# A change to a kernel

A Trainium2 kernel in raw Bass for eight cores. Each change is traced through the code before it is run; then its result is given, and at the end why.

## The inputs

The reference program's inputs, by name, type and shape, before any split over the cores:

~~~text
x: float32 [1, 16, 2048, 2048]
L0_conv_w: float32 [1, 16, 16]
L0_conv_qw1: float32 [1, 2048, 1, 2, 16]
L0_conv_qw2: float32 [1, 2048, 1, 2, 16]
L0_conv_kw1: float32 [1, 2048, 1, 2, 16]
L0_conv_kw2: float32 [1, 2048, 1, 2, 16]
L0_conv_qdd: float32 [1, 2048, 1, 16]
L0_conv_kdd: float32 [1, 2048, 1, 16]
L1_conv_qw1: float32 [1, 2048, 1, 2, 16]
L1_conv_qw2: float32 [1, 2048, 1, 2, 16]
L1_conv_kw1: float32 [1, 2048, 1, 2, 16]
L1_conv_kw2: float32 [1, 2048, 1, 2, 16]
L1_conv_qdd: float32 [1, 2048, 1, 16]
L1_conv_kdd: float32 [1, 2048, 1, 16]
L1_conv_w: float32 [1, 16, 16]
~~~

## The kernel

This version passes the check below. Lines that stand in the diff are not repeated here, as marked.

~~~python
# ... lines 1 to 3 stand in the diff
ALU = mybir.AluOpType
# ... lines 5 to 11 stand in the diff
TB = 128
SB = 2
# ... lines 14 to 355 stand in the diff
    from concourse.bass_utils import run_bass_kernel_spmd
    _, M, T, S = inputs["x"].shape
    E = P // M
    HALVES = T // E // TB
    STRIPS = S // CORES // SB
    arrays = [{} for _ in range(CORES)]
    nc = bacc.Bacc("TRN2", target_bir_lowering=False, num_devices=1)
    def dram(name, every):
        for core, a in enumerate(every):
            arrays[core][name] = a
        return nc.dram_tensor(name, every[0].shape, F32, kind="ExternalInput").ap()
    def layers(part):
        return np.stack([np.asarray(inputs[f"L{l}_conv_{part}"]) for l in range(LAYERS)]).squeeze()
    def own(a):
        return [np.ascontiguousarray(c) for c in a]
    xs = np.asarray(inputs["x"]).reshape(M, E, HALVES, BATCHES, MATS, CORES, STRIPS, SB)
    x = dram("x_tiles", own(xs.transpose(5, 6, 2, 3, 0, 1, 4, 7).reshape(CORES, STRIPS, HALVES, BATCHES, P, MATS, SB)))
    base = dram("base", [np.repeat(layers("w"), E, axis=1)] * CORES)
    def factors(kind):
        first = np.concatenate([layers(kind + "w1"), layers(kind + "dd")[:, :, None]], axis=2)
        second = layers(kind + "w2")
        first = first.transpose(3, 0, 1, 2)
        second = np.broadcast_to(second.reshape(1, *second.shape[:2], RANK * M), (*first.shape[:3], RANK * M))
        return np.concatenate([first, second], axis=3)
    q = factors("q").reshape(M, LAYERS, E, HALVES, PIECES, -1).transpose(1, 3, 4, 0, 2, 5)
    q_factors = dram("q_factors", [np.ascontiguousarray(q).reshape(LAYERS, HALVES, PIECES, P, -1)] * CORES)
    k = factors("k").reshape(M, LAYERS, CORES, STRIPS, PIECES, -1).transpose(2, 1, 3, 4, 0, 5)
    k_factors = dram("k_factors", own(np.repeat(k, E, axis=4)))
    out = nc.dram_tensor("out_tiles", x.shape, F32, kind="ExternalOutput").ap()
    build(nc, x, base, q_factors, k_factors, out)
    r = run_bass_kernel_spmd(nc, arrays, core_ids=list(range(CORES)))
    ys = np.stack([r.results[c]["out_tiles"] for c in range(CORES)])
    ys = ys.reshape(CORES, STRIPS, HALVES, BATCHES, M, E, MATS, SB).transpose(4, 5, 2, 3, 6, 0, 1, 7)
    return np.ascontiguousarray(ys).reshape(1, M, T, S)
~~~

## The check

Each version is built for the chip and then run in the instruction-level simulator with its race detector on. The run must end, and the outputs must be finite and agree with the reference within bounds. A version can fail by a data race, a semaphore race, a deadlock, NaN or inf, wrong values, a read of memory that it has not written, or a refusal by the build. The simulator fills memory that was never written with NaN and refuses most reads of bytes that still belong to an earlier tile.

## Change 1, to the kernel above

~~~diff
--- before.py
+++ after.py
@@ -1,3 +1,4 @@
+import itertools
 from contextlib import ExitStack
 import concourse.bass as bass
 from concourse import mybir
@@ -5,7 +6,9 @@
 ACT = mybir.ActivationFunctionType
 AX = mybir.AxisListType
 F32 = mybir.dt.float32
-P = 128
+P = 64
+FULL = 128
+SIDES = FULL // P
 LAYERS = 2
 RANK = 2
 CORES = 8
@@ -14,342 +17,506 @@
 MATS = TB
 BATCHES = TB // MATS
 PIECES = 1
-SIDE = 128
-PAIRS = SIDE // SB
+ROWS = TB
+HALF = ROWS // SIDES
+PAIRS = 32
+COLS = PAIRS * SB
 GROUP = 8
-GROUPS = SIDE // GROUP
+GROUPS = COLS // GROUP
 GROUP_PAIRS = GROUP // SB
-SLOTS = 4
-ROUND = GROUP * SLOTS
-ROUNDS = SIDE // ROUND
-RINGS = 2
-STAGES = 8
-AHEAD = STAGES - RINGS
+SLOTS = 3
+K_RING = 3
+LAG = 2
+PIECE = 16
 FIRSTS = RANK + 1
-DEPTH = 3
-WARMUPS = 9
-PARTS = 2
-PHASES = (("k", 0), ("q", 0), ("q", 1), ("k", 1))
+DEPTHS = {"dve": 4, "pool": 3}
+WARMUPS = 20
+AHEAD = 5
 def build(nc, x, base, q_factors, k_factors, out):
     STRIPS, HALVES = x.shape[:2]
     M = base.shape[2]
     FACTORS = FIRSTS + RANK * M
     E = P // M
-    BLOCKS = STRIPS // PAIRS
-    TILES = [(h, bl) for h in range(HALVES) for bl in range(BLOCKS)]
-    STEPS = [(tile, p, r) for tile in range(len(TILES)) for p in range(len(PHASES)) for r in range(ROUNDS)]
-    assert x.shape[2] == 1 and TB == SIDE
-    def table_of(step):
-        tile, p, r = STEPS[step]
-        kind, layer = PHASES[p]
-        return kind, layer, TILES[tile][kind == "k"], r
-    first_step = {}
-    for step in range(len(STEPS)):
-        first_step.setdefault(table_of(step), step)
-    fresh = [step for step in range(len(STEPS)) if first_step[table_of(step)] == step]
-    again = [step for step in range(len(STEPS)) if step not in fresh]
-    whole, early, late = range(ROUND), range(ROUND // 2), range(ROUND // 2, ROUND)
-    dve_steps = (1, 3)
-    items = {"dve": [(0, early)] + [(step, whole) for step in dve_steps]}
-    items["pool"] = [(0, late)] + [(step, whole) for step in fresh if step and step not in dve_steps]
+    SHARES = FULL // M
+    BANDS = HALVES // SIDES
+    ACROSS = STRIPS // PAIRS
+    BLOCKS = [(band, across) for band in range(BANDS) for across in range(ACROSS)]
+    N = len(BLOCKS)
+    BLOCK_SHARES = COLS // PIECE
+    assert x.shape[2] == 1 and GROUPS * GROUP == HALF and SIDES * GROUP == PIECE
+    SEQ = []
+    for n in range(N + 1):
+        for c in range(GROUPS):
+            SEQ += [("k0", n, c)] * (n < N) + [("k1", n - 1, c)] * (n > 0)
+        for g in range((GROUPS + LAG) * (n < N)):
+            SEQ += [("q0", n, g)] * (g < GROUPS) + [("q1", n, g - LAG)] * (g >= LAG)
+    AT = {group: i for i, group in enumerate(SEQ)}
+    LEAVES_BY = {"k0": "act", "q1": "act", "q0": "dve", "k1": "dve"}
+    LEFT = {b: {group: i for i, group in enumerate(g for g in SEQ if LEAVES_BY[g[0]] == b)} for b in ("act", "dve")}
+    LAYER = {"k0": 0, "q0": 0, "q1": 1, "k1": 1}
+    def chunk(kind, n, c):
+        return c if (n % 2 == 0) == (kind == "k0") else GROUPS - 1 - c
+    def in_order(n):
+        return [chunk("k0", n, c) for c in range(GROUPS)]
+    rows = lambda band, layer: [("rows", (band, layer, g)) for g in range(GROUPS)]
+    first_rows = rows(0, 0)
+    items = {
+        "dve": [("piece", (0, 0)), *first_rows[:5], ("piece", (1, 0)), *first_rows[5:]],
+        "pool": rows(0, 1) + [("piece", (0, 1)), ("piece", (1, 1))] + [
+            ("rows", (1, layer, g)) for g in range(GROUPS) for layer in range(LAYERS)],
+    }
+    KEPT = {(0, 1): 0, (1, 1): 1}
     with ExitStack() as ctx:
         def sb(name, shape):
             return ctx.enter_context(nc.sbuf_tensor(name, shape, F32))
         def sem(name):
             return ctx.enter_context(nc.semaphore(name))
-        tiles_sb = [sb(f"tile{h}", [P, PAIRS, SIDE, SB]) for h in range(2)]
-        ring = sb("ring", [P, RINGS, ROUND, M, E])
-        table = sb("table", [P, STAGES, ROUND, M])
-        ident = sb("ident", [P, P])
-        same_e = sb("same_e", [P, E])
-        same_m = sb("same_m", [P, M])
-        base_sb = sb("base_sb", [P, LAYERS, M])
-        warm = sb("warm", [P, 1])
-        factors = {b: sb(f"{b}_factors", [P, DEPTH, ROUND, FACTORS]) for b in items}
-        diags = {b: sb(f"{b}_diag", [P, ROUND, M]) for b in items}
-        tables = nc.dram_tensor("tables", [len(fresh), P, ROUND, M], F32).ap()
-        prod = ctx.enter_context(nc.psum_tensor("prod", [P, SLOTS, GROUP, P], F32))
+        x_tile = sb("x_tile", [FULL, 2, PAIRS, ROWS, SB])
+        y_tile = sb("y_tile", [FULL, PAIRS + GROUP_PAIRS, ROWS, SB])
+        q_mats = sb("q_mats", [FULL, LAYERS, GROUPS, SIDES, GROUP, M, E])
+        k_mats = sb("k_mats", [FULL, LAYERS, K_RING, GROUP, M, E])
+        q_table = sb("q_table", [FULL, LAYERS, GROUPS, PIECE, M])
+        k_table = sb("k_table", [FULL, LAYERS, COLS, M])
+        same_e = sb("same_e", [FULL, E])
+        same_m = sb("same_m", [FULL, M])
+        same_m_of_piece = sb("same_m_of_piece", [FULL, M])
+        base_sb = sb("base_sb", [FULL, LAYERS, M])
+        pool_factors = sb("pool_factors", [FULL, DEPTHS["pool"], PIECE, FACTORS])
+        pool_diag = sb("pool_diag", [FULL, PIECE, M])
+        columns = nc.dram_tensor("columns", [LAYERS, 2, M, SHARES, PIECE * M], F32).ap()
+        prod = ctx.enter_context(nc.psum_tensor("prod", [FULL, SLOTS, SIDES, GROUP * HALF], F32))
+        mask = ctx.enter_context(nc.psum_tensor("mask", [FULL, E], F32))
+        idle = ctx.enter_context(nc.psum_tensor("idle", [FULL, 2 * PIECE * M], F32))
+        LENT = GROUPS // 2
+        room = x_tile[:, 1, :LENT * GROUP_PAIRS, :, :].rearrange("p a t w -> p (a t w)")
+        sizes = [FULL, BLOCK_SHARES * FULL, 1, PIECE * M, 2 * PIECE * M] + [PIECE * FACTORS] * DEPTHS["dve"]
+        ends = list(itertools.accumulate(sizes))
+        ident, to_all, warm, dve_diag, pieces, *dve_factors = [room[:, end - size:end] for size, end in zip(sizes, ends)]
+        to_all = to_all.rearrange("p (s n) -> p s n", n=FULL)
+        pieces = pieces.rearrange("p (i r n) -> p i r n", i=2, n=M)
+        diags = {"dve": dve_diag.rearrange("p (r n) -> p r n", n=M), "pool": pool_diag[:, :, :]}
+        factors = {"dve": [f.rearrange("p (r f) -> p r f", f=FACTORS) for f in dve_factors],
+                   "pool": [pool_factors[:, i, :, :] for i in range(DEPTHS["pool"])]}
+        half_table = PIECE * M
+        lent_slot = prod[:, SLOTS - 1, 0, :]
+        sent_to = [idle[:, :half_table], idle[:, half_table:], lent_slot[:, :half_table], lent_slot[:, half_table:]]
         base_loaded = sem("base_loaded")
         x_loaded = [sem(f"x_loaded{c}") for c in range(GROUPS)]
         stored = [sem(f"stored{c}") for c in range(GROUPS)]
-        factors_loaded = {b: [sem(f"{b}_factors_loaded{i}") for i in range(DEPTH)] for b in items}
+        factors_loaded = {b: [sem(f"{b}_factors_loaded{i}") for i in range(DEPTHS[b])] for b in items}
         ident_zero = sem("ident_zero")
         ident_ready = sem("ident_ready")
         masks_ready = sem("masks_ready")
         base_ready = sem("base_ready")
         warmed = sem("warmed")
+        to_all_ready = sem("to_all_ready")
+        sent = sem("sent")
+        sent_copied = sem("sent_copied")
         multiplied_out = {b: sem(f"{b}_multiplied_out") for b in items}
         summed = {b: sem(f"{b}_summed") for b in items}
         built = {b: sem(f"{b}_built") for b in items}
-        saved = [sem(f"saved{i}") for i in range(STAGES)]
-        reloaded = [sem(f"reloaded{i}") for i in range(STAGES)]
-        filled = {b: [sem(f"{b}_filled{i}") for i in range(RINGS)] for b in ("dve", "act")}
-        first_filled = {b: sem(f"{b}_first_filled") for b in filled}
+        saved = {what: sem(f"saved{what[0]}{what[1]}") for what in ((0, 0), (1, 0), (0, 1), (1, 1))}
+        k_loaded = [sem(f"k_loaded{i}") for i in range(LAYERS)]
+        k_filled = [[sem(f"k{i}_filled{s}") for s in range(K_RING)] for i in range(LAYERS)]
+        q_filled = [sem(f"q_filled{i}") for i in range(LAYERS)]
         multiplied = sem("multiplied")
-        act_evac = sem("act_evac")
-        dve_evac = sem("dve_evac")
-        part_multiplied = sem("part_multiplied")
-        part_added = sem("part_added")
-        def group(tile, p, b):
-            return (tile * len(PHASES) + p) * GROUPS + b
-        def evacuated(tile, p, b):
-            return (act_evac, dve_evac)[p % 2], (tile * 2 + p // 2) * GROUPS + b + 1
-        own_es = {"dve": range(E // 2), "act": range(E // 2, E)}
-        def wait_filled(eng, step):
-            for b in ("dve", "act"):
-                eng.wait_ge(filled[b][step % RINGS], step // RINGS + 1)
-        def built_by(step, those):
-            b = "dve" if (step, those) in items["dve"] else "pool"
-            return built[b], items[b].index((step, those)) + 1
-        def slot_count(some, step):
-            return sum(s % STAGES == step % STAGES and s <= step for s in some)
-        def saved_by(step):
-            return saved[step % STAGES], slot_count(fresh, step) * 16
+        left = {b: sem(f"left_by_{b}") for b in ("act", "dve")}
+        def done(kind, n, g):
+            return multiplied, AT[kind, n, g] + 1
+        def evacuated(kind, n, g):
+            b = LEAVES_BY[kind]
+            return left[b], LEFT[b][kind, n, g] + 1
+        def built_by(kind, what):
+            b = next(b for b in items if (kind, what) in items[b])
+            return built[b], items[b].index((kind, what)) + 1
+        def factor_dmas(b, i):
+            kind, what = items[b][i]
+            return SHARES if kind == "piece" else (1, SIDES)[what[1]]
+        def factors_there(b, i):
+            slot = i % DEPTHS[b]
+            return factors_loaded[b][slot], sum(factor_dmas(b, o) for o in range(slot, i + 1, DEPTHS[b])) * 16
+        def load_factors(eng, b, i, shares=range(SHARES)):
+            kind, what = items[b][i]
+            if i >= DEPTHS[b]:
+                eng.wait_ge(built[b], i - DEPTHS[b] + 1)
+            there, loaded = factors[b][i % DEPTHS[b]], factors_loaded[b][i % DEPTHS[b]]
+            if kind == "piece":
+                layer, half = what
+                for share in shares:
+                    first = (half * SHARES + share) * PIECE // SB
+                    some = k_factors[layer, first:first + PIECE // SB, 0, :, :].rearrange("a (m e) f -> e m a f", e=E)
+                    eng.dma_start(there[share * M:(share + 1) * M, :, :].rearrange("p (a w) f -> p a (w f)", w=SB),
+                                  some[0]).then_inc(loaded, 16)
+                return
+            band, layer, g = what
+            some = q_factors[layer, band * SIDES:(band + 1) * SIDES, 0].rearrange("h p (b r) -> h p b r", b=SIDES)
+            some = some[:, :, :, g * GROUP * FACTORS:(g + 1) * GROUP * FACTORS]
+            if layer == 0:
+                eng.dma_start(there.rearrange("p (b r) f -> p b (r f)", b=SIDES), some.rearrange("h p b r -> (h p) b r")
+                              ).then_inc(loaded, 16)
+                return
+            for b in range(SIDES):
+                eng.dma_start(there[b * P:(b + 1) * P, :, :].rearrange("p (h r) f -> p h (r f)", h=SIDES),
+                              some[:, :, b, :].rearrange("h p r -> p h r")).then_inc(loaded, 16)
         def make(eng, b, i):
-            step, those = items[b][i]
-            kind, layer = table_of(step)[:2]
-            count = len(those)
-            sums = sum(2 if table_of(o)[0] == "q" else 1 for o, _ in items[b][:i])
-            entries, diag = table[:, step % STAGES, those.start:those.stop, :], diags[b][:, :count, :]
-            factor = factors[b][:, i % DEPTH, :count, :]
-            first = factor[:, :, :RANK].rearrange("p r (f o) -> p r f o", o=1).broadcast_to([P, count, RANK, M])
-            of_diag = factor[:, :, RANK:FIRSTS].broadcast_to([P, count, M])
+            kind, what = items[b][i]
+            sums = i + sum(o == "rows" for o, _ in items[b][:i])
+            diag, factor = diags[b], factors[b][i % DEPTHS[b]]
+            first = factor[:, :, :RANK].rearrange("p r (f o) -> p r f o", o=1).broadcast_to([FULL, PIECE, RANK, M])
+            of_diag = factor[:, :, RANK:FIRSTS].broadcast_to([FULL, PIECE, M])
             second = factor[:, :, FIRSTS:].rearrange("p r (f n) -> p r f n", f=RANK)
-            eng.wait_ge(factors_loaded[b][i % DEPTH], (i // DEPTH + 1) * 16)
+            same = same_m_of_piece if kind == "piece" else same_m
+            def all_rows(a):
+                return a.rearrange("p (o n) -> p o n", o=1).broadcast_to([FULL, PIECE, M])
+            eng.wait_ge(*factors_there(b, i))
             if i:
                 eng.wait_ge(built[b], i)
-            eng.tensor_tensor(diag, same_m[:, :].rearrange("p (o n) -> p o n", o=1).broadcast_to([P, count, M]),
-                              of_diag, ALU.mult).then_inc(multiplied_out[b], 1)
+            eng.tensor_tensor(diag, all_rows(same[:, :]), of_diag, ALU.mult).then_inc(multiplied_out[b], 1)
             eng.tensor_tensor(second, second, first, ALU.mult).then_inc(multiplied_out[b], 1)
-            if kind == "q":
+            if kind == "rows":
+                band, layer, g = what
+                entries = q_table[:, layer, g, :, :]
                 eng.wait_ge(base_ready, 1)
                 eng.wait_ge(multiplied_out[b], i * 2 + 1)
-                eng.tensor_tensor(diag, diag, base_sb[:, layer, :].rearrange("p (o n) -> p o n", o=1).broadcast_to(
-                    [P, count, M]), ALU.add).then_inc(summed[b], 1)
+                eng.tensor_tensor(diag, diag, all_rows(base_sb[:, layer, :]), ALU.add).then_inc(summed[b], 1)
                 sums += 1
-            if step >= STAGES:
-                wait_filled(eng, step - STAGES)
-                if step - STAGES in fresh:
-                    eng.wait_ge(*saved_by(step - STAGES))
+                if band:
+                    eng.wait_ge(q_filled[layer], g + 1)
+                    for piece, kept in KEPT.items():
+                        if (layer, g) == (0, kept):
+                            eng.wait_ge(saved[piece], 16)
+            elif what in KEPT:
+                entries = q_table[:, 0, KEPT[what], :, :]
+                eng.wait_ge(q_filled[0], KEPT[what] + 1)
+            else:
+                entries = pieces[:, what[0], :, :]
             eng.wait_ge(multiplied_out[b], i * 2 + 2)
             eng.tensor_tensor(entries, second[:, :, 0, :], second[:, :, 1, :], ALU.add).then_inc(summed[b], 1)
             eng.wait_ge(summed[b], sums + 1)
             eng.tensor_tensor(entries, entries, diag, ALU.add).then_inc(built[b], 1)
-        def ready_to_spread(eng, step, those):
-            if step >= RINGS:
-                tile, p, r = STEPS[step - RINGS]
-                eng.wait_ge(multiplied, group(tile, p, r * SLOTS + SLOTS - 1) + 1)
-            if step in fresh:
-                eng.wait_ge(*built_by(step, those))
+        def number(n, c):
+            return n * GROUPS + c
+        def k_filled_for(layer, n, c):
+            i = number(n, c)
+            return k_filled[layer][i % K_RING], i // K_RING + 1
+        def k_ready(eng, layer, n, c):
+            i = number(n, c)
+            if i >= K_RING:
+                eng.wait_ge(*done(("k0", "k1")[layer], *divmod(i - K_RING, GROUPS)))
+            if layer == 0 and n == 0:
+                eng.wait_ge(sent, BLOCK_SHARES)
+                if c >= GROUPS // 2:
+                    eng.wait_ge(sent_copied, 1)
             else:
-                eng.wait_ge(reloaded[step % STAGES], slot_count(again, step) * 16)
-        def to_spread(step, those, e):
-            return (ring[:, step % RINGS, those.start:those.stop, :, e],
-                    table[:, step % STAGES, those.start:those.stop, :])
-        def tile_of(tile, p, b):
-            kind, layer = PHASES[p]
-            buf = tiles_sb[(tile + 1 - layer) % 2]
-            if kind == "k":
-                return buf[:, b * GROUP_PAIRS:(b + 1) * GROUP_PAIRS, :, :]
-            return buf[:, :, b * GROUP:(b + 1) * GROUP, :]
-        def products(p, b):
-            v = prod[:, b % SLOTS, :, :]
-            if PHASES[p][0] == "k":
-                return v.rearrange("p (a w) t -> p a t w", w=SB)
-            return v.rearrange("p t (a w) -> p a t w", w=SB)
-        part_pairs = GROUP_PAIRS // PARTS
-        def in_parts(tile, p, b):
-            return group(tile, p, b) >= group(len(TILES), 0, 0) - SLOTS
-        def parts_of(b):
-            first = (b - (GROUPS - SLOTS)) * PARTS + 1
-            return [(first + i, slice(i * part_pairs, (i + 1) * part_pairs)) for i in range(PARTS)]
+                eng.wait_ge(k_loaded[layer], (n + layer) * SIDES * 16)
+        def k_source(layer, n, c):
+            at = chunk(("k0", "k1")[layer], n, c)
+            if layer == 0 and n == 0 and c < GROUPS // 2:
+                return idle[:, :].rearrange("p (r n) -> p r n", n=M)[:, at * GROUP:(at + 1) * GROUP, :]
+            return k_table[:, layer, at * GROUP:(at + 1) * GROUP, :]
+        def k_target(layer, n, c):
+            return k_mats[:, layer, number(n, c) % K_RING, :, :, :]
+        def q_ready(eng, band, layer, g):
+            eng.wait_ge(*built_by("rows", (band, layer, g)))
+            if band:
+                eng.wait_ge(*done(("q0", "q1")[layer], band * ACROSS - 1, g))
+        def q_target(layer, g):
+            return q_mats[:, layer, g, :, :, :, :].rearrange("p b r n e -> p (b r) n e")
+        def spread_all(eng, target, source, of_e, count):
+            shape = [FULL, count, M, E]
+            return eng.tensor_tensor(target, source.rearrange("p j (n o) -> p j n o", o=1).broadcast_to(shape),
+                                     of_e[:, :].rearrange("p (a b e) -> p a b e", a=1, b=1).broadcast_to(shape), ALU.mult)
+        def strips(of, n, at):
+            band, across = BLOCKS[n]
+            first = across * PAIRS + at * GROUP_PAIRS
+            return of[first:first + GROUP_PAIRS, band * SIDES:(band + 1) * SIDES, 0, :, :, :].rearrange(
+                "k h p t w -> (h p) k t w")
+        def x_chunk(n, at):
+            return x_tile[:, n % 2, at * GROUP_PAIRS:(at + 1) * GROUP_PAIRS, :, :]
+        def y_first(n):
+            return n % 2 * GROUP_PAIRS
+        def y_chunk(n, at):
+            first = y_first(n) + at * GROUP_PAIRS
+            return y_tile[:, first:first + GROUP_PAIRS, :, :]
+        def targets(kind, n, g):
+            slot = AT[kind, n, g] % SLOTS
+            if kind in ("k0", "k1"):
+                there = (y_chunk, x_chunk)[LAYER[kind]](n, chunk(kind, n, g))
+                return [(there, prod[:, slot, :, :].rearrange("p a (r k w) -> p k (a r) w", k=GROUP_PAIRS, w=SB))]
+            there = (y_tile[:, y_first(n):y_first(n) + PAIRS, :, :], x_tile[:, n % 2, :, :, :])[LAYER[kind]]
+            return [(there[:, :, a * HALF + g * GROUP:a * HALF + (g + 1) * GROUP, :],
+                     prod[:, slot, a, :].rearrange("p (r k w) -> p k r w", r=GROUP, w=SB)) for a in range(SIDES)]
         block = ctx.enter_context(nc.Block())
         @block.sync
         def _(sp):
-            def strips(of, tile, those):
-                h, bl = TILES[tile]
-                first = bl * PAIRS
-                return of[first + those.start:first + those.stop, h, 0, :, :, :].rearrange("a p t w -> p a t w")
-            def load_x(tile, c):
-                those = slice(c * GROUP_PAIRS, (c + 1) * GROUP_PAIRS)
-                sp.dma_start(tiles_sb[tile % 2][:, those, :, :], strips(x, tile, those)).then_inc(x_loaded[c], 16)
-            def store(tile, c):
-                first = c * GROUP_PAIRS
-                if not in_parts(tile, 3, c):
-                    sp.wait_ge(*evacuated(tile, 3, c))
-                    sp.dma_start(strips(out, tile, slice(first, first + GROUP_PAIRS)), tile_of(tile, 3, c)
-                                 ).then_inc(stored[c], 16)
-                    return
-                for n, part in parts_of(c):
-                    sp.wait_ge(part_added, n)
-                    sp.dma_start(strips(out, tile, slice(first + part.start, first + part.stop)),
-                                 tile_of(tile, 3, c)[:, part, :, :]).then_inc(stored[c], 16)
-            def load_factors(b, i):
-                step, those = items[b][i]
-                kind, layer, which, r = table_of(step)
-                if i >= DEPTH:
-                    sp.wait_ge(built[b], i - DEPTH + 1)
-                dst = factors[b][:, i % DEPTH, :len(those), :].rearrange("p r f -> p (r f)")
-                first = r * ROUND + those.start
-                if kind == "q":
-                    src = q_factors[layer, which, 0][:, first * FACTORS:(first + len(those)) * FACTORS]
-                else:
-                    first = (which * SIDE + first) // SB
-                    src = k_factors[layer, first:first + len(those) // SB, 0, :, :].rearrange("a p f -> p a f")
-                    dst = dst.rearrange("p (a f) -> p a f", f=SB * FACTORS)
-                sp.dma_start(dst, src).then_inc(factors_loaded[b][i % DEPTH], 16)
-            def save(step):
-                for those in (early, late) if step == 0 else (whole,):
-                    sp.wait_ge(*built_by(step, those))
-                sp.dma_start(tables[fresh.index(step)], table[:, step % STAGES, :, :]
-                             ).then_inc(saved[step % STAGES], 16)
-            def reload(step):
-                wait_filled(sp, step - STAGES)
-                if step - STAGES in fresh:
-                    sp.wait_ge(*saved_by(step - STAGES))
-                origin = first_step[table_of(step)]
-                sp.wait_ge(*saved_by(origin))
-                sp.dma_start(table[:, step % STAGES, :, :], tables[fresh.index(origin)]
-                             ).then_inc(reloaded[step % STAGES], 16)
-            load_factors("dve", 0)
-            load_factors("pool", 0)
+            def load_x(n, at):
+                if n >= 2:
+                    sp.wait_ge(stored[at], (n - 1) * 16)
+                elif n == 1 and at < LENT:
+                    sp.wait_ge(built["dve"], len(items["dve"]))
+                    sp.wait_ge(saved[0, 0], 16)
+                    sp.wait_ge(saved[1, 0], 16)
+                sp.dma_start(x_chunk(n, at), strips(x, n, at)).then_inc(x_loaded[at], 16)
+            def store(n, c):
+                at = chunk("k1", n, c)
+                sp.wait_ge(*evacuated("k1", n, c))
+                sp.dma_start(strips(out, n, at), x_chunk(n, at)).then_inc(stored[at], 16)
+            def save(what):
+                layer, half = what
+                sp.wait_ge(*built_by("piece", what))
+                source = q_table[:, 0, KEPT[what], :, :] if what in KEPT else pieces[:, layer, :, :]
+                sp.dma_start(columns[layer, half].rearrange("m s f -> s m f"), source.rearrange("p r n -> p (r n)")
+                             ).then_inc(saved[what], 16)
+            def load_columns(layer, n):
+                if n:
+                    for c in range(GROUPS - K_RING, GROUPS):
+                        sp.wait_ge(*k_filled_for(layer, n - 1, c))
+                half, part = divmod(BLOCKS[n][1], 2)
+                sp.wait_ge(saved[layer, half], 16)
+                some = columns[layer, half, :, part * BLOCK_SHARES:(part + 1) * BLOCK_SHARES, :].rearrange("m s f -> m (s f)")
+                for i in range(SIDES):
+                    sp.dma_start(k_table[i * P:(i + 1) * P, layer, :, :].rearrange("p r n -> p (r n)"),
+                                 some.rearrange("m (o f) -> m o f", o=1).broadcast_to([M, E, COLS * M])
+                                 ).then_inc(k_loaded[layer], 16)
+            load_factors(sp, "dve", 0, range(SHARES // 2))
             load_x(0, 0)
-            load_factors("dve", 1)
             load_x(0, 1)
-            load_factors("pool", 1)
+            load_factors(sp, "pool", 0)
+            for i in range(SIDES):
+                sp.dma_start(base_sb[i * P:(i + 1) * P, :, :], base.rearrange("l p n -> p l n")).then_inc(base_loaded, 16)
+            load_factors(sp, "dve", 1)
             load_x(0, 2)
-            sp.dma_start(base_sb[:, :, :], base.rearrange("l p n -> p l n")).then_inc(base_loaded, 16)
             load_x(0, 3)
-            load_factors("dve", 2)
-            load_x(0, 4)
-            load_factors("pool", 2)
-            for c in range(5, 9):
-                load_x(0, c)
-            load_factors("pool", 3)
-            for c in range(9, GROUPS):
-                load_x(0, c)
-            for step, (tile, p, r) in enumerate(STEPS):
-                if step in fresh:
-                    save(step)
-                later = step + AHEAD
-                if later in again:
-                    reload(later)
-                elif (later, whole) in items["pool"] and items["pool"].index((later, whole)) > DEPTH:
-                    load_factors("pool", items["pool"].index((later, whole)))
-                if p == 3:
-                    for c in range(r * SLOTS, (r + 1) * SLOTS):
-                        if tile + 1 < len(TILES):
-                            sp.wait_ge(multiplied, group(tile, p, c) + 1)
-                            load_x(tile + 1, c)
-                        store(tile, c)
+            load_factors(sp, "pool", 1)
+            load_factors(sp, "dve", 2)
+            for at in range(4, GROUPS):
+                sp.wait_ge(x_loaded[at - 4], 16)
+                load_x(0, at)
+                if at == 5:
+                    load_factors(sp, "dve", 3)
+                    load_factors(sp, "pool", 2)
+            save((0, 0))
+            for i in range(4, 9):
+                load_factors(sp, "dve", i)
+                load_factors(sp, "pool", i - 1)
+            load_columns(0, 1)
+            for at in in_order(1)[:GROUPS - LENT]:
+                load_x(1, at)
+            save((1, 0))
+            load_columns(1, 0)
+            for at in in_order(1)[GROUPS - LENT:]:
+                load_x(1, at)
+            next_factors = iter(range(8, len(items["pool"])))
+            def more_factors(count):
+                for i in itertools.islice(next_factors, count):
+                    load_factors(sp, "pool", i)
+            more_factors(3)
+            for n in range(1, N + 1):
+                for c in range(GROUPS):
+                    store(n - 1, c)
+                    if n > 1 and c % 4 == 3:
+                        more_factors(1)
+                if n == 1:
+                    save((0, 1))
+                    save((1, 1))
+                if n + 1 < N:
+                    load_columns(0, n + 1)
+                if n < N:
+                    load_columns(1, n)
+                    for i, at in enumerate(in_order(n + 1) * (n + 1 < N)):
+                        load_x(n + 1, at)
+                        if i % 2:
+                            more_factors(1)
             for c in range(GROUPS):
-                sp.wait_ge(stored[c], (len(TILES) + (PARTS - 1) * in_parts(len(TILES) - 1, 3, c)) * 16)
+                sp.wait_ge(stored[c], N * 16)
         @block.gpsimd
         def _(pool):
+            def k_spread(n, c):
+                k_ready(pool, 0, n, c)
+                spread_all(pool, k_target(0, n, c), k_source(0, n, c), same_e, GROUP).then_inc(k_filled_for(0, n, c)[0], 1)
+            def q_spread(g):
+                q_ready(pool, 1, 1, g)
+                if g:
+                    pool.wait_ge(q_filled[1], GROUPS + g)
+                spread_all(pool, q_target(1, g), q_table[:, 1, g, :, :], same_e, PIECE).then_inc(q_filled[1], 1)
             pool.memset(ident[:, :], 0.0).then_inc(ident_zero, 1)
             pool.wait_ge(ident_zero, 1)
             pool.affine_select(out=ident[:, :], in_=ident[:, :], compare_op=ALU.not_equal, fill=1.0,
-                               base=0, pattern=[[-1, P]], channel_multiplier=1).then_inc(ident_ready, 1)
-            pool.wait_ge(masks_ready, 2)
-            for i in range(len(items["pool"])):
-                make(pool, "pool", i)
+                               base=0, pattern=[[-1, FULL]], channel_multiplier=1).then_inc(ident_ready, 1)
+            pool.wait_ge(masks_ready, 4)
+            next_item = iter(range(len(items["pool"])))
+            def build_more(count):
+                for i in itertools.islice(next_item, count):
+                    make(pool, "pool", i)
+            build_more(GROUPS)
+            for n in range(1, N):
+                k_spread(n, 0)
+                k_spread(n, 2)
+                if n == BANDS * ACROSS // 2:
+                    q_spread(1)
+                    q_spread(3)
+                build_more(1 if n == 1 else 2)
+                k_spread(n, 4)
+                k_spread(n, 6)
+                if n == BANDS * ACROSS // 2:
+                    q_spread(5)
+                    q_spread(7)
+                build_more(1 if n == 1 else 0)
+                build_more(4)
         @block.vector
         def _(dve):
-            def spread(step, those, es):
-                ready_to_spread(dve, step, those)
-                for e in es:
-                    dst, src = to_spread(step, those, e)
-                    last = dve.tensor_scalar(dst, src, same_e[:, e:e + 1], None, ALU.mult)
-                last.then_inc(first_filled["dve"] if those == early else filled["dve"][step % RINGS], 1)
-            def evacuate(tile, p, b):
-                there = tile_of(tile, p, b)
-                if in_parts(tile, p, b):
-                    for n, part in parts_of(b):
-                        dve.wait_ge(part_multiplied, n)
-                        dve.tensor_tensor(there[:, part, :, :], products(p, b)[:, part, :, :], there[:, part, :, :],
-                                          ALU.add).then_inc(part_added, 1)
-                    return
-                dve.wait_ge(multiplied, group(tile, p, b) + 1)
-                dve.tensor_tensor(there, products(p, b), there, ALU.add).then_inc(dve_evac, 1)
+            def k_spread(layer, n, c):
+                k_ready(dve, layer, n, c)
+                of_e = same_e if layer == 0 and c < GROUPS // 2 else mask
+                spread_all(dve, k_target(layer, n, c), k_source(layer, n, c), of_e, GROUP
+                           ).then_inc(k_filled_for(layer, n, c)[0], 1)
+            def q_spread(band, g):
+                q_ready(dve, band, 0, g)
+                spread_all(dve, q_target(0, g), q_table[:, 0, g, :, :], mask, PIECE).then_inc(q_filled[0], 1)
+            def add(kind, n, g):
+                if g == 0:
+                    dve.wait_ge(*evacuated({"q0": "k0", "k1": "q1"}[kind], n, GROUPS - 1))
+                dve.wait_ge(*done(kind, n, g))
+                for there, some in targets(kind, n, g):
+                    last = dve.tensor_tensor(there, some, there, ALU.add)
+                last.then_inc(left["dve"], 1)
             dve.wait_ge(ident_ready, 1)
-            dve.tensor_reduce(same_m[:, :], ident[:, :].rearrange("p (m e) -> p m e", e=E), AX.X, ALU.add
+            dve.tensor_reduce(same_m[:, :], ident[:, :].rearrange("p (i m e) -> p m i e", i=SIDES, e=E), AX.XY, ALU.add
                               ).then_inc(masks_ready, 1)
             dve.tensor_reduce(same_e[:, :], ident[:, :].rearrange("p (m e) -> p e m", e=E), AX.X, ALU.add
                               ).then_inc(masks_ready, 1)
-            dve.wait_ge(masks_ready, 2)
+            dve.tensor_reduce(mask[:, :], ident[:, :].rearrange("p (m e) -> p e m", e=E), AX.X, ALU.add
+                              ).then_inc(masks_ready, 1)
+            dve.tensor_reduce(same_m_of_piece[:, :], ident[:, :].rearrange("p (s m) -> p m s", m=M), AX.X, ALU.add
+                              ).then_inc(masks_ready, 1)
+            dve.wait_ge(masks_ready, 4)
+            for i in range(SIDES):
+                some = ident[:, :BLOCK_SHARES * M].rearrange("p (s m o) -> p s m o", m=M, o=1)
+                dve.tensor_copy(to_all[:, :, i * P:(i + 1) * P].rearrange("p s (m e) -> p s m e", e=E),
+                                some.broadcast_to([FULL, BLOCK_SHARES, M, E])).then_inc(to_all_ready, 1)
             make(dve, "dve", 0)
-            spread(0, early, own_es["dve"])
-            spread(0, late, own_es["dve"])
-            for step, (tile, p, r) in enumerate(STEPS):
-                if step + 1 in dve_steps:
-                    make(dve, "dve", dve_steps.index(step + 1) + 1)
-                if step + 1 < len(STEPS):
-                    spread(step + 1, whole, own_es["dve"])
-                if step == 0:
-                    dve.wait_ge(base_loaded, 16)
-                    dve.tensor_tensor(base_sb[:, :, :], base_sb[:, :, :],
-                                      same_m[:, :].rearrange("p (o n) -> p o n", o=1).broadcast_to([P, LAYERS, M]),
-                                      ALU.add).then_inc(base_ready, 1)
-                if p % 2:
-                    if r == 0:
-                        dve.wait_ge(*evacuated(tile, p - 1, GROUPS - 1))
-                    for s in range(SLOTS):
-                        evacuate(tile, p, r * SLOTS + s)
+            for c in range(K_RING):
+                k_spread(0, 0, c)
+            dve.wait_ge(base_loaded, SIDES * 16)
+            dve.tensor_tensor(base_sb[:, :, :], base_sb[:, :, :],
+                              same_m[:, :].rearrange("p (o n) -> p o n", o=1).broadcast_to([FULL, LAYERS, M]),
+                              ALU.add).then_inc(base_ready, 1)
+            make(dve, "dve", 1)
+            k_spread(0, 0, 3)
+            k_spread(0, 0, 4)
+            make(dve, "dve", 2)
+            k_spread(0, 0, 5)
+            k_spread(0, 0, 6)
+            q_spread(0, 0)
+            make(dve, "dve", 3)
+            k_spread(0, 0, 7)
+            q_spread(0, 1)
+            q_spread(0, 2)
+            for g in range(3, 5):
+                make(dve, "dve", g + 1)
+                q_spread(0, g)
+            for n in range(N + 1):
+                if n:
+                    for c in range(GROUPS):
+                        add("k1", n - 1, c)
+                        if c + K_RING < GROUPS:
+                            k_spread(1, n - 1, c + K_RING)
+                if n == N:
+                    break
+                for g in range(GROUPS):
+                    add("q0", n, g)
+                    if n == 0 and g < 4:
+                        make(dve, "dve", 6 + g)
+                        if g:
+                            q_spread(0, 4 + g)
+                    if n == ACROSS - 1:
+                        q_spread(1, g)
+                    if 4 < g:
+                        k_spread(1, n, g - 5)
         @block.scalar
         def _(act):
-            def spread(step, those, es):
-                ready_to_spread(act, step, those)
-                for e in es:
-                    dst, src = to_spread(step, those, e)
-                    last = act.activation(dst, src, ACT.Copy, scale=same_e[:, e:e + 1])
-                last.then_inc(first_filled["act"] if those == early else filled["act"][step % RINGS], 1)
-            def evacuate(tile, p, b):
-                if p == 0 and tile:
-                    act.wait_ge(stored[b], tile * 16)
-                act.wait_ge(multiplied, group(tile, p, b) + 1)
-                act.activation(tile_of(tile, p, b), products(p, b), ACT.Copy).then_inc(act_evac, 1)
-            act.wait_ge(masks_ready, 2)
+            def spread(target, source):
+                for e in range(E):
+                    last = act.activation(target[:, :, :, e], source, ACT.Copy, scale=same_e[:, e:e + 1])
+                return last
+            def k_spread(n, c):
+                k_ready(act, 0, n, c)
+                spread(k_target(0, n, c), k_source(0, n, c)).then_inc(k_filled_for(0, n, c)[0], 1)
+            def q_spread(band, g):
+                q_ready(act, band, 1, g)
+                if band:
+                    act.wait_ge(q_filled[1], band * GROUPS + g)
+                spread(q_target(1, g), q_table[:, 1, g, :, :]).then_inc(q_filled[1], 1)
+            def copy(kind, n, g):
+                act.wait_ge(*done(kind, n, g))
+                for there, some in targets(kind, n, g):
+                    last = act.activation(there, some, ACT.Copy)
+                last.then_inc(left["act"], 1)
+            load_factors(act, "dve", 0, range(SHARES // 2, SHARES))
+            act.wait_ge(masks_ready, 4)
             act.activation(warm[:, :], same_e[:, :1], ACT.Copy).then_inc(warmed, 1)
             act.wait_ge(warmed, 1)
-            spread(0, early, own_es["act"])
-            spread(0, late, own_es["act"])
-            for step, (tile, p, r) in enumerate(STEPS):
-                if step + 1 < len(STEPS):
-                    spread(step + 1, whole, own_es["act"])
-                if p % 2 == 0:
-                    for s in range(SLOTS):
-                        evacuate(tile, p, r * SLOTS + s)
+            act.wait_ge(sent, BLOCK_SHARES)
+            act.activation(k_table[:, 0, COLS // 2:, :].rearrange("p r n -> p (r n)"), lent_slot, ACT.Copy
+                           ).then_inc(sent_copied, 1)
+            for n in range(N):
+                for c in range(GROUPS):
+                    copy("k0", n, c)
+                    if n == 0 and c % 2:
+                        q_spread(0, c // 2)
+                    if n and c % 2 == 0 and c + K_RING < GROUPS:
+                        k_spread(n, c + K_RING)
+                for g in range(GROUPS):
+                    if n == 0 and g < 4:
+                        q_spread(0, 4 + g)
+                    copy("q1", n, g)
+                    if n == ACROSS - 1 and g % 2 == 0:
+                        q_spread(1, g)
+                    if g == 6 and n + 1 < N:
+                        k_spread(n + 1, 1)
         @block.tensor
         def _(pe):
             pe.wait_ge(ident_ready, 1)
             for j in range(WARMUPS):
-                pe.matmul(prod[:, SLOTS - 1, j % GROUP, :], ident[:, :], ident[:, :], start=True, stop=True)
-            for step, (tile, p, r) in enumerate(STEPS):
-                kind, layer = PHASES[p]
-                src = tiles_sb[(tile + layer) % 2]
-                for s in range(SLOTS):
-                    b = r * SLOTS + s
-                    g = group(tile, p, b)
-                    if step == 0 and s == 0:
-                        pe.wait_ge(first_filled["dve"], 1)
-                        pe.wait_ge(first_filled["act"], 1)
-                    elif s == 0 or (step == 0 and s * GROUP == late.start):
-                        wait_filled(pe, step)
-                    if g >= SLOTS:
-                        pe.wait_ge(*evacuated(*divmod((g - SLOTS) // GROUPS, len(PHASES)), (g - SLOTS) % GROUPS))
-                    if p == 0:
-                        pe.wait_ge(x_loaded[b], tile * 16 + 16)
-                    if p == 2:
-                        pe.wait_ge(*evacuated(tile, 1, b))
-                    for j in range(GROUP):
-                        at = b * GROUP + j
-                        cols = src[:, at // SB, :, at % SB] if kind == "k" else src[:, :, at, :]
-                        last = pe.matmul(prod[:, s, j, :], ring[:, step % RINGS, s * GROUP + j, :, :].rearrange(
-                            "p n e -> p (n e)"), cols, start=True, stop=True)
-                        if in_parts(tile, p, b) and (j + 1) % (part_pairs * SB) == 0:
-                            last.then_inc(part_multiplied, 1)
-                    if not in_parts(tile, p, b):
-                        last.then_inc(multiplied, 1)
+                pe.matmul(idle[:, :FULL], ident[:, :], ident[:, :], start=True, stop=True)
+            pe.wait_ge(to_all_ready, SIDES)
+            pe.wait_ge(*built_by("piece", (0, 0)))
+            for share in range(BLOCK_SHARES):
+                pe.matmul(sent_to[share], to_all[:, share, :], pieces[:, 0, :, :].rearrange("p r n -> p (r n)"),
+                          start=True, stop=True).then_inc(sent, 1)
+            for i, (kind, n, g) in enumerate(SEQ):
+                layer, slot = LAYER[kind], i % SLOTS
+                if layer == 0:
+                    src = x_tile[:, n % 2, :, :, :]
+                else:
+                    src = y_tile[:, y_first(n):y_first(n) + PAIRS, :, :]
+                if kind in ("k0", "k1"):
+                    pe.wait_ge(*k_filled_for(layer, n, g))
+                else:
+                    pe.wait_ge(q_filled[layer], n // ACROSS * GROUPS + g + 1)
+                if kind == "k0":
+                    pe.wait_ge(x_loaded[chunk(kind, n, g)], (n + 1) * 16)
+                if kind == "q1":
+                    pe.wait_ge(*evacuated("q0", n, g))
+                if i >= SLOTS:
+                    pe.wait_ge(*evacuated(*SEQ[i - SLOTS]))
+                if i == SLOTS - 1:
+                    pe.wait_ge(sent_copied, 1)
+                for j in range(GROUP):
+                    for b in range(SIDES):
+                        for a in range(SIDES):
+                            tile = slice(a * P, (a + 1) * P)
+                            if kind in ("k0", "k1"):
+                                mat = k_mats[tile, layer, number(n, g) % K_RING, j, :, :]
+                                at = chunk(kind, n, g) * GROUP + j
+                                some = src[tile, at // SB, b * HALF:(b + 1) * HALF, at % SB]
+                                there = prod[b * P:(b + 1) * P, slot, a, :].rearrange("p (r j) -> p r j", j=GROUP)[:, :, j]
+                            else:
+                                mat = q_mats[tile, layer, g, b, j, :, :]
+                                some = src[tile, :, b * HALF + g * GROUP + j, :]
+                                there = prod[b * P:(b + 1) * P, slot, a, j * COLS:(j + 1) * COLS]
+                            last = pe.matmul(there, mat.rearrange("p n e -> p (n e)"), some, start=True, stop=True)
+                last.then_inc(multiplied, 1)
 def kernel(**inputs):
     import numpy as np
     import concourse.bacc as bacc
~~~

### Trace

1. Hunks in the diff's order.
- Constants: `P = 64`, `FULL = 128`, `SIDES = 2`, `SLOTS = 3`, `K_RING = 3`, `LAG = 2`, `PIECE = 16`, `AHEAD = 5` (unused in the printed lines).
- Schedule: `SEQ`, `AT`, `LEFT`, `chunk`, `items` and `KEPT` replace `STEPS` and `TILES`.
- Buffers: `x_tile`, `y_tile`, `q_mats`, `k_mats`, `q_table`, `k_table`, pool factors; scratch lent from `x_tile[:, 1, ...]`; PSUM `prod`, `mask`, `idle`; DRAM `columns`.
- Semaphores: `sent`, `sent_copied`, `saved`, `k_loaded`, `k_filled`, `q_filled`, `left` and others.
- Sync: loads, stores, saves and column loads. Pool: builds, even-numbered layer-0 k spreads, odd layer-1 q spreads of band 1. DVE and ACT: remaining spreads, adds and copies. PE: 64x64 tiles.

2. Sizes. `lent_slot` has 512 columns and is cut at `half_table = PIECE * M`; `idle` has `2 * PIECE * M`. The two halves match at M = 16, giving E = 4, SHARES = 8, FACTORS = 35, GROUPS = 8, BLOCK_SHARES = 4. `items` names bands 0 and 1, so BANDS = 2. `columns` holds two halves of 8 shares of 16 columns, and `divmod(BLOCKS[n][1], 2)` gives ACROSS = 4, so N = 8.

3. SBUF bytes per partition: 65536 (x) + 36864 (y) + 65536 (q_mats) + 12288 (k_mats) + 16384 (q_table) + 8192 (k_table) + 16 + 64 + 64 + 128 (small ones) + 6720 + 1024 = 212816. The Trainium skill (SBUF page) gives about 208 KiB usable, which is 212992. It fits, but barely. The lent room has 4096 floats and `sizes` sum to 128 + 512 + 1 + 256 + 512 + 2240 = 3649, so that fits too.

4. PSUM: `prod` takes 6 banks, `idle` one and `mask` one if each tensor starts on a bank, which the printed lines do not settle. Do two row tiles share a bank? The row tile is `a` and the output is `prod[..., slot, a, ...]`, so each row tile has its own bank; the column tiles `b` share a bank on disjoint partitions, which is allowed. DVE spreads take one PSUM input each: in the layer-0 k spreads `same_e` with `idle` for c < 4 and `mask` with `k_table` for c >= 4, in the others `mask` with `k_table` or `q_table`. Pool reads only SBUF.

5. Who frees the lent room? `load_x(1, at)` for at < 4 waits `built["dve"]` at 10 and both layer saves of half 0. DVE reaches its tenth build only after waiting `sent` at 4, thus after PE's reads of `ident`, `to_all` and `pieces`, and after `sent_copied`, thus after the write of `warm`. That closes.

6. First trip of k spreads. Numbers 0..7 of block 0 are all DVE. c = 3 waits `done("k0", 0, 0)`; PE may run k0(0,0) once filled and x is loaded. PE at i = 2 waits `sent_copied`, which ACT gives after `sent` reaches 4. No cycle here. `load_columns(0, 1)` waits for c = 5, 6, 7 before overwriting, and DVE queue order covers c = 4.

7. Later layer-0 spreads: Pool takes c = 0, 2, 4, 6; ACT takes 1 (at `g == 6` of the block before) and 3, 5, 7 (via `c + K_RING`). Do two engines increment one `k_filled` ambiguously? Number i uses slot i % 3, and i waits for the matmul of i - 3, which itself waited for that fill. The increments are ordered.
A middle trip in block 1: Pool c = 4 is number 12 and waits for number 9, (1,1), filled by ACT at block 0, g = 6. In block 0 no spread of Pool holds ACT there, so it proceeds.

8. The band change. Do the alternating layer-1 q spreads hold each other up? ACT, at n = ACROSS - 1 = 3:
`copy("q1", n, g)`, then `if n == ACROSS - 1 and g % 2 == 0: q_spread(1, g)`, then `if g == 6 and n + 1 < N: k_spread(n + 1, 1)`.
Its spread waits `act.wait_ge(q_filled[1], band * GROUPS + g)`. After band 0 the count is 8.
- g = 0: needs 8, raises to 9.
- g = 2: needs 10, so Pool's `q_spread(1)`.
- g = 4: needs 12, so Pool's `q_spread(3)`, raises to 13.
- g = 6: needs 14, so Pool's `q_spread(5)`.

9. Pool at `n == BANDS * ACROSS // 2`, which is 4: `k_spread(4, 0)`, `k_spread(4, 2)`, `q_spread(1)`, `q_spread(3)`, `build_more(2)`, `k_spread(4, 4)`, `k_spread(4, 6)`, and only then `q_spread(5)`.
Numbers 32 and 34 need the matmuls of 29 and 31, both in block 3, so these two pass. q_spread(1) and (3) meet ACT's increments at 9 and 11 and pass.
`k_spread(4, 4)` is number 36. `k_ready` waits `done("k0", *divmod(33, 8))`, i.e. `done("k0", 4, 1)`.

10. What does `done("k0", 4, 1)` need? PE first executes `pe.wait_ge(*k_filled_for(0, 4, 1))`: number 33, slot 0, value 12. Could another filler supply it? Pool's calls are only c = 0, 2, 4, 6; DVE does layer 0 only for n = 0; ACT's in-loop call gives c = 3, 5, 7. Only ACT's `k_spread(n + 1, 1)` at n = 3, g = 6 fills it, and it stands after `q_spread(1, 6)` in ACT's stream.
The next number of slot 0, 36, is the one Pool is waiting to write, so it cannot raise the count.
There is a second link of the same kind: the groups run q1(3,7), k0(4,0), k1(3,0), k0(4,1), so k0(4,1) reuses the slot of q1(3,7), whose copy is ACT's g = 7, again after the blocked spread.

11. The cycle: ACT waits for `q_filled[1]` at 14 and the count stays 13; Pool's q_spread(5) stands behind k_spread(4,4); that waits for PE's k0(4,1); PE waits for ACT's k_spread(4,1), behind the blocked ACT instruction. Each engine runs its own stream in order and waits hold the sequencer; the Trainium skill's engine overview gives each engine its own stream, and the PSUM page calls the ACT and Pool queues strict FIFO. Does any other ACROSS break it? With BANDS = 2 both conditions become `ACROSS - 1` and `ACROSS`, so the pairing and the cycle stay.

12. Remaining places. Layout: layer 0 factors go to partition (h p) with b in the free dimension, layer 1 to partition b with h in the free dimension, matching `q_mats[tile, layer, g, b, j]` in both layers. `q_filled[1]` increments are ordered across ACT and Pool by the very waits of step 8 and by Pool's own `pool.wait_ge(q_filled[1], GROUPS + g)`. `y_first` shifts by `GROUP_PAIRS`, and `chunk` reverses order on alternate blocks, so k0 of block n+1 writes into room whose matching k1 reads are ordered by the sequence. No earlier certain fault shows.

13. Weighing: the cycle at the band change does not depend on timing, since each wait has only one possible supplier. The small SBUF margin and the placement of `mask` are possible refusals only. The forecast is that blocks 0 to 2 run and most of block 3, and the run stops with ACT at the band-1 spread of g = 6, unless the build finds the cycle sooner.

Verdict before the run: it deadlocks (chance of passing: 4 in 100).

### Result

The version deadlocked.

~~~text
DeadlockException: Deadlock detected!
simulate(): machine quiescent with 48 timeline(s) still parked — deadlock:
  core 0 I-1080: parked on SemWait { wait: SyncWait { sync_type: semaphore, id: 118, ant_name: Some("dve_factors_loaded1"), wait_mode: sem_ge_imm, wait_value: Some(48), wait_reg: None }, receive_overhead_ns: 11 }
  core 0 I-130: parked on SemWait { wait: SyncWait { sync_type: semaphore, id: 136, ant_name: Some("dve_built"), wait_mode: sem_ge_imm, wait_value: Some(10), wait_reg: None }, receive_overhead_ns: 0 }
  core 0 I-1705: parked on SemWait { wait: SyncWait { sync_type: semaphore, id: 152, ant_name: Some("multiplied"), wait_mode: sem_ge_imm, wait_value: Some(18), wait_reg: None }, receive_overhead_ns: 8 }
[cut]
~~~

## Trying a fix

The message, cut after three waits, shows `dve_factors_loaded1` short of 48. `items["dve"]` has ten entries; item 9 shares slot 1 with items 1 and 5, one DMA each. SP loads 0 to 3, then `for i in range(4, 9):` stops at 8. DVE's `make(dve, "dve", 9)` parks, SP's `load_x(1, 3)` awaits `dve_built` 10, and ACT awaits `multiplied` 18. SP must issue item 9 before `load_x(1, 3)`; after that loop its slot frees at build 6.

One more printed fault: steps 8 to 11's real cycle, needing Pool's `q_spread(5)` and `q_spread(7)` before `k_spread(n, 4)`. As a precaution, an SP wait also puts each `load_x(1, at)` behind the increments of `load_x(0, at)`.

~~~diff
--- before.py
+++ after.py
@@ -251,4 +251,6 @@
         def _(sp):
             def load_x(n, at):
+                if n == 1:
+                    sp.wait_ge(x_loaded[at], 16)
                 if n >= 2:
                     sp.wait_ge(stored[at], (n - 1) * 16)
@@ -300,4 +302,5 @@
                 load_factors(sp, "dve", i)
                 load_factors(sp, "pool", i - 1)
+            load_factors(sp, "dve", 9)
             load_columns(0, 1)
             for at in in_order(1)[:GROUPS - LENT]:
@@ -356,10 +359,9 @@
                     q_spread(1)
                     q_spread(3)
+                    q_spread(5)
+                    q_spread(7)
                 build_more(1 if n == 1 else 2)
                 k_spread(n, 4)
                 k_spread(n, 6)
-                if n == BANDS * ACROSS // 2:
-                    q_spread(5)
-                    q_spread(7)
                 build_more(1 if n == 1 else 0)
                 build_more(4)
~~~

The third DMA brings slot 1 to 48, so all ten DVE builds finish. At the band change Pool's spread 5 needs only count 13 and spread 7 only 15, both supplied before any layer-0 matrix of group 4, so ACT can reach `k_spread(4, 1)`. Pool's 26 builds end before block 4. The new SP wait concerns loads already issued. The remaining risk is a race or wrong values in the long part that has not yet run. Chance of passing: 77 in 100.

The patched version passed the check.

The pass confirms that the item 9 load ends the stop; the patched version was not run on a chip. It cures the fault. The Pool move and the `x_loaded` wait were never tested alone, so neither is proven. Two sentences above need correction. To break the cycle, only `q_spread(5)` has to stand before `k_spread(n, 4)`; `q_spread(7)` could have stayed. Pool's spreads 5 and 7 do not need the counts 13 and 15 alone: `q_ready` also makes each wait for its table build and for the matmul group `q1` of block 3 that last reads the old matrices. By the printed code, giving spread 6 to Pool instead of ACT would also break the cycle.

## Why change 1 failed

A wait on a DMA semaphore can pass only if the streams together issue, without needing that wait to pass first, at least the increments that it counts; the rule comes from the code. Before the change the DVE list had three items, and the sync stream loaded 0, 1 and 2 by name, so none was left over. A chip would hang too: the Trainium skill's page on debugging hangs names unsatisfiable semaphore waits as a cause.

The trace in hindsight. The outcome was forecast rightly, but by a fault that the run did not reach: steps 8 to 11 decided it with a cycle at the band change, while the run stopped in block 0.

Step 5, "DVE reaches its tenth build", is false: `built["dve"]` stops at 9. Step 12, "No earlier certain fault shows", is false: the missing load is certain and earlier. Step 13, "blocks 0 to 2 run and most of block 3", is false: nothing passes position 16 of `SEQ`. Step 7, "so it proceeds", is false for this run too: ACT stops at g = 3 of block 0 and never reaches the spread at g = 6.

The step 11 cycle recounts correctly (13 against 14; number 36 waits for 33), but no run reached it. The patched version lacks it, since Pool's `q_spread(5)` and `q_spread(7)` now stand before `k_spread(n, 4)`; ACT's spreads are unchanged. Step 2 inferred M and ACROSS from shapes, and step 4 left bank placement open.

To carry over. When a hand-written load schedule feeds a list of build items, compare every range of loaded indices with the length of each list, and compare each slot's DMA total with the last value waited for.
